# A change to a kernel

A Trainium2 kernel in Tile for eight cores. Each change is traced through the code before it is run; then its result is given, and at the end why.

## The inputs

From the reference program:

~~~python
kernel_name = 'mk_flamingo_gated_d1_seqx_r4_28e059'
~~~

The reference program's inputs, by name, type and shape, before any split over the cores:

~~~text
x: bfloat16 [16, 256, 512]
ctx_2048: bfloat16 [16, 256, 512]
g_xattn: bfloat16 [1]
g_ffn: bfloat16 [1]
L0_xattn_time_decay: bfloat16 [512]
L0_xattn_time_first: bfloat16 [512]
L0_ffn_router: bfloat16 [512, 8]
L0_ffn_w_up_gate: bfloat16 [8, 512, 704]
L0_ffn_w_down: bfloat16 [8, 352, 512]
L0_ffn_shared_w_up_gate: bfloat16 [512, 2816]
L0_ffn_shared_w_down: bfloat16 [1408, 512]
~~~

## The kernel

This version passes the check below.

~~~python
from concourse import bass, mybir
from concourse.masks import make_identity
from concourse.libnrt import TRN2_NUM_CORES_PER_NODE, PhysicalAddress, get_dma_mask_from_physical, logical_to_physical_core_id
AF = mybir.ActivationFunctionType
ALU = mybir.AluOpType
AX = mybir.AxisListType
F32 = mybir.dt.float32
BF = mybir.dt.bfloat16
U32 = mybir.dt.uint32
I32 = mybir.dt.int32
P = 128
D = 512
T = 256
E = 8
I = 352
J = 1408
CAP = 1280.0
SHIFT = 20.0
W = 130
NT = 15
NS = 11
NODE = TRN2_NUM_CORES_PER_NODE
def routes(node_id_4):
    phys = [logical_to_physical_core_id(lg, node_id_4, trn_type="TRN2") for lg in range(NODE)]
    return {phys[lg]: (lg % 8, phys[lg - lg % 8]) for lg in range(NODE)}
def input_shard_spec():
    c = ("core_a", "core_b", "hbm")
    return {"x": (c, None, None), "ctx_2048": (c, None, None)}
def kernel(tc, ins, outs):
    nc = tc.nc
    out = outs[0]
    pid = nc.partition_id()
    groups = [list(range(8))]
    with (
        tc.sbuf_pool(name="const", bufs=1) as cp,
        tc.sbuf_pool(name="wts", bufs=1) as wp,
        tc.sbuf_pool(name="wk", bufs=1) as sp,
        tc.sbuf_pool(name="wk2", bufs=2) as sp2,
        tc.sbuf_pool(name="wk4", bufs=3) as sp4,
        tc.psum_pool(name="ps", bufs=2) as pp,
    ):
        ep_cm = tc.sbuf_pool(name='early', bufs=1)
        ep = ep_cm.__enter__()
        x_sb = ep.tile([P, 4, D], BF, name="x_sb")
        v_sb = ep.tile([P, 4, D], BF, name="v_sb")
        td = cp.tile([P, 4], BF, name="td")
        tf = cp.tile([P, 4], BF, name="tf")
        gg = cp.tile([P, 2], BF, name="gg")
        rt = cp.tile([P, 4, E], BF, name="rt")
        for h in range(2):
            nc.sync.dma_start(out=x_sb[:, h, :], in_=ins["x"][0, h * P:(h + 1) * P, :])
        nc.sync.dma_start(out=td[:], in_=ins["L0_xattn_time_decay"][:].rearrange("(c p) -> p c", p=P))
        nc.sync.dma_start(out=tf[:], in_=ins["L0_xattn_time_first"][:].rearrange("(c p) -> p c", p=P))
        nc.sync.dma_start(out=x_sb[:, 2:4, :], in_=ins["x"][1].rearrange("(h p) d -> p h d", p=P))
        for b in range(2):
            nc.sync.dma_start(out=v_sb[:, 2 * b:2 * b + 2, :], in_=ins["ctx_2048"][b].rearrange("(h p) d -> p h d", p=P))
        nc.sync.dma_start(out=gg[:, 0:1], in_=ins["g_xattn"][:].unsqueeze(0).broadcast_to([P, 1]))
        nc.sync.dma_start(out=gg[:, 1:2], in_=ins["g_ffn"][:].unsqueeze(0).broadcast_to([P, 1]))
        nc.sync.dma_start(out=rt[:], in_=ins["L0_ffn_router"].rearrange("(c p) e -> p c e", p=P))
        wsu = wp.tile([P, 4, 2 * J], BF, name="wsu")
        for c in range(4):
            nc.sync.dma_start(out=wsu[:, c, :], in_=ins["L0_ffn_shared_w_up_gate"][c * P:(c + 1) * P, :])
        wsd = wp.tile([P, 11, D], BF, name="wsd")
        WU = 4 * 2 * I
        weu = wp.tile([P, E * WU], BF, name="weu")
        wed = wp.tile([P, E * 3 * D], BF, name="wed")
        xnd = nc.dram_tensor("xnd", [4 * P, D], BF)
        obuf = nc.dram_tensor("obuf", [NT * P, D], BF)
        loads = []
        for e in range(E):
            w3 = e * 3 * D
            for dst, src in ((weu[:, e * WU:(e + 1) * WU].rearrange("p (c m) -> p c m", c=4),
                              ins["L0_ffn_w_up_gate"][e].rearrange("(c p) m -> p c m", p=P)),
                             (wed[:, w3:w3 + 2 * D].rearrange("p (c d) -> p c d", c=2),
                              ins["L0_ffn_w_down"][e, 0:256, :].rearrange("(c p) d -> p c d", p=P)),
                             (wed[0:96, w3 + 2 * D:w3 + 3 * D], ins["L0_ffn_w_down"][e, 256:352, :])):
                loads.append(nc.sync.dma_start(out=dst, in_=src).ins)
        loads.append(nc.sync.dma_start(out=wsd[:], in_=ins["L0_ffn_shared_w_down"].rearrange("(c p) d -> p c d", p=P)).ins)
        nc.scalar.preload_act_table_set("natural_log_exp_and_others")
        nosync = mybir.DependencyInfo(mybir.DependencyClass.NoSync, mybir.DependencyReason.DATA)
        tp_cm = tc.sbuf_pool(name='tmp', bufs=2)
        tp = tp_cm.__enter__()
        zz = cp.tile([P, D], BF, name="zz")
        nc.vector.memset(zz[:], 0.0)
        idf = cp.tile([P, P], F32, name="idf")
        make_identity(nc, idf[:])
        idb = cp.tile([P, P], BF, name="idb")
        make_identity(nc, idb[:])
        epst = cp.tile([P, 1], F32, name="epst")
        nc.gpsimd.memset(epst[:], 1e-5)
        mh = cp.tile([P, 4], F32, name="mh")
        nc.gpsimd.memset(mh[:], -0.5)
        EEs = [tp.tile([P, 2, 2, 4, W], BF, name="EE") for b in range(2)]
        for EE in EEs:
            nc.gpsimd.memset(EE[:, :, :, :, 0:1], 0.0)
        ew = cp.tile([P, 4], F32, name="ew")
        nc.scalar.activation(ew[:], td[:], AF.Exp)
        nc.scalar.activation(ew[:], ew[:], AF.Exp, scale=-1.0)
        uab = cp.tile([P, 2, 4], F32, name="uab")
        nc.gpsimd.tensor_scalar(uab[:, 0, :], tf[:], -1.0, 0.0, op0=ALU.mult, op1=ALU.min)
        nc.gpsimd.tensor_scalar(uab[:, 1, :], tf[:], 0.0, None, op0=ALU.min)
        AB = cp.tile([P, 2, 4], F32, name="AB")
        ab_exp = nc.scalar.activation(AB[:], uab[:], AF.Exp)
        EW = ep.tile([P, 2, 4, W], F32, name="EW")
        for h in range(2):
            nc.gpsimd.tensor_copy(EW[:, h], ew[:].unsqueeze(2).broadcast_to([P, 4, W]))
            nc.gpsimd.memset(EW[:, h, :, 0:3 - h], 0.0)
        dg = ep.tile([P, 2, 4, P], BF, name="dg")
        for c in range(4):
            for j in range(2):
                nc.gpsimd.tensor_scalar(dg[:, j, c, :], idb[:], AB[:, j, c:c + 1], None, op0=ALU.mult)
        ltri = cp.tile([P, 8, 8], F32, name="ltri")
        nc.gpsimd.memset(ltri[:], 1.0)
        nc.gpsimd.affine_select(out=ltri[:], in_=ltri[:], pattern=[[1, 8], [-1, 8]], compare_op=ALU.is_gt,
                                fill=0.0, base=0, channel_multiplier=0)
        tri = cp.tile([P, P], BF, name="tri")
        nc.gpsimd.memset(tri[:], 1.0)
        nc.gpsimd.affine_select(out=tri[:], in_=tri[:], pattern=[[1, P]], compare_op=ALU.is_gt,
                                fill=0.0, base=0, channel_multiplier=-1)
        ones = cp.tile([P, P], BF, name="ones")
        nc.gpsimd.memset(ones[:], 1.0)
        iota8 = cp.tile([P, 8], F32, name="iota8")
        nc.gpsimd.iota(iota8[:], pattern=[[1, 8]], base=0, channel_multiplier=0, allow_small_or_imprecise_dtypes=True)
        iota16 = cp.tile([P, 16], F32, name="iota16")
        nc.gpsimd.iota(iota16[:], pattern=[[1, 16]], base=0, channel_multiplier=0, allow_small_or_imprecise_dtypes=True)
        iotap = cp.tile([P, 1], F32, name="iotap")
        nc.gpsimd.iota(iotap[:], pattern=[[0, 1]], base=0, channel_multiplier=1, allow_small_or_imprecise_dtypes=True)
        thr = cp.tile([P, 8, 4], F32, name="thr")
        nc.gpsimd.iota(thr[:], pattern=[[0, 8], [128, 4]], base=0, channel_multiplier=0, allow_small_or_imprecise_dtypes=True)
        ttc = cp.tile([P, 4, 2, 16], F32, name="ttc")
        nc.gpsimd.iota(ttc[:], pattern=[[1, 4], [0, 2], [0, 16]], base=0, channel_multiplier=0, allow_small_or_imprecise_dtypes=True)
        io1 = cp.tile([P, P], F32, name="io1")
        nc.gpsimd.iota(io1[:], pattern=[[1, P]], base=0, channel_multiplier=0, allow_small_or_imprecise_dtypes=True)
        iota128 = cp.tile([P, P], BF, name="iota128")
        nc.gpsimd.tensor_copy(iota128[:], io1[:])
        NX = 4
        Xb = [cp.tile([P, D], BF, name="Xb%d" % i) for i in range(NX)]
        for X in Xb:
            nc.gpsimd.memset(X[:], 0.0)
        x2 = sp.tile([P, 4, D], F32, name="x2")
        xnr = sp.tile([P, 4, D], BF, name="xnr")
        xnT = sp.tile([P, 4, 512], BF, name="xnT")
        lg = sp.tile([P, 4, E], F32, name="lg")
        hT = sp.tile([P, 11, 512], BF, name="hT")
        tg = cp.tile([P, 2], F32, name="tg")
        sync = mybir.DependencyInfo(mybir.DependencyClass.Sync, mybir.DependencyReason.DATA)
        def load_after(i, inst):
            tc.add_manual_dep(loads[i], inst.name, sync, reason="weights needed later")
        chain, pchain, achain = [], [], []
        def ordered(ch):
            def add(bi):
                if ch:
                    tc.add_manual_dep(bi.ins, ch[-1].name, nosync, reason="order of the WKV steps")
                ch.append(bi.ins)
                return bi
            return add
        dve, pool, act = ordered(chain), ordered(pchain), ordered(achain)
        achain.append(ab_exp.ins)
        last_exp = []
        warm = pp.tile([P, D], F32, name="warm", tag="pd")
        def keep_warm(n, after=None):
            for i in range(n):
                m = nc.tensor.matmul(warm[:], lhsT=zz[:, 0:P], rhs=zz[:], start=True, stop=True)
                if after is not None:
                    tc.add_manual_dep(m.ins, after.name, nosync, reason="between the WKV steps")
        mvs, rss, ks, vTs, vts, kTs, kms = [], [], [], [], [], {}, []
        for b in range(2):
            mvs.append(cp.tile([P, 2, 2], F32, name="mva%d" % b))
            rss.append(cp.tile([P, 2], F32, name="rsa%d" % b))
            ks.append(ks[0] if b else ep.tile([P, 2, D], F32, name="k_sb"))
            kms.append(cp.tile([P, 4], F32, name="km%d" % b))
            vTs.append(tp.tile([P, 4, T], BF, name="vs"))
        def ln_bn(b, h):
            st = sp2.tile([P, 6], F32, name="sta")
            dve(nc.vector.bn_stats(st[:], x_sb[:, 2 * b + h, :]))
            nc.vector.bn_aggr(mvs[b][:, h, :], st[:])
        def ln_rs(b):
            act(nc.scalar.activation(rss[b][:], mvs[b][:, :, 1], AF.Ln, bias=epst[:]))
            act(nc.scalar.activation(rss[b][:], rss[b][:], AF.Exp, scale=-0.5))
        def ln_k(b, h):
            dve(nc.vector.tensor_scalar(ks[b][:, h, :], x_sb[:, 2 * b + h, :], mvs[b][:, h, 0:1], rss[b][:, h:h + 1],
                                        op0=ALU.subtract, op1=ALU.mult))
        def ln_k_act(b, h):
            nm = sp2.tile([P, 1], F32, name="nma")
            dve(nc.vector.scalar_tensor_tensor(nm[:], mvs[b][:, h, 0:1], -1.0, rss[b][:, h:h + 1], op0=ALU.mult, op1=ALU.mult))
            act(nc.scalar.activation(ks[b][:, h, :], x_sb[:, 2 * b + h, :], AF.Identity, bias=nm[:], scale=rss[b][:, h:h + 1]))
        def v_t(b):
            vT = pp.tile([P, 4, T], BF, name="vT", tag="pa")
            for c in range(4):
                for h in range(2):
                    t = nc.tensor.transpose(vT[:, c, h * P:(h + 1) * P], v_sb[:, 2 * b + h, c * P:(c + 1) * P], idb[:])
            vts.append(vT)
            return t.ins
        def v_copy(b):
            act(nc.scalar.copy(vTs[b][:], vts[b][:]))
        def k_t(b):
            for cc in range(2):
                kTs[b, cc] = pp.tile([P, 2, 2, P], F32, name="kT", tag="pb" if b == 0 else "pc")
            for cc in range(2):
                for h in range(2):
                    for c2 in range(2):
                        c = 2 * cc + c2
                        t = nc.tensor.transpose(kTs[b, cc][:, c2, h, :], ks[b][:, h, c * P:(c + 1) * P], idf[:])
            return t.ins
        def k_max(b, cc):
            sl = slice(2 * cc, 2 * cc + 2)
            dve(nc.vector.tensor_reduce(kms[b][:, sl], kTs[b, cc][:].rearrange("p c h t -> p c (h t)"), axis=AX.X, op=ALU.max))
            dve(nc.vector.tensor_scalar(kms[b][:, sl], kms[b][:, sl], -1.0, SHIFT, op0=ALU.mult, op1=ALU.add))
        def k_exp(b, cc):
            for c2 in range(2):
                c = 2 * cc + c2
                last_exp.append(act(nc.scalar.activation(EEs[b][:, :, 0, c, 2:W], kTs[b, cc][:, c2], AF.Exp, bias=kms[b][:, c:c + 1])).ins)
        def wkv_ev(b, h):
            (dve if (b, h) == (0, 0) else pool)((nc.vector if (b, h) == (0, 0) else nc.gpsimd).tensor_mul(EEs[b][:, h, 1, :, 2:W], EEs[b][:, h, 0, :, 2:W], vTs[b][:, :, h * P:(h + 1) * P]))
        Ss, nds, xs, rs_ = {}, {}, {}, {}
        first_nd, first_xt, first_lp, up_mm = {}, {}, {}, []
        def wkv_scan(tt, a):
            b, h = tt // 2, tt % 2
            EE = EEs[b]
            src = EE[:, 0, a, :, 2:3] if h == 0 else Ss[tt - 1][:, a, :, W - 1:W]
            dve(nc.vector.tensor_copy(EE[:, h, a, :, 1:2], src))
            if a == 0:
                Ss[tt] = tp.tile([P, 2, 4, W], BF, name="S")
            S = Ss[tt]
            dve(nc.vector.tensor_tensor_scan(S[:, a].rearrange("p c t -> p (c t)"), EW[:, h].rearrange("p c t -> p (c t)"),
                                             EE[:, h, a].rearrange("p c t -> p (c t)"), 0.0, op0=ALU.mult, op1=ALU.add))
            ps = nds[tt, a] = pp.tile([P, D], F32, name="nd%d" % a, tag="pb")
            for c in range(4):
                m = nc.tensor.matmul(ps[:, c * P:(c + 1) * P], lhsT=S[:, a, c, 1:W - 1], rhs=dg[:, 0, c, :], start=True, stop=False)
                if c == 0:
                    first_nd[tt, a] = m.ins
                t = nc.tensor.matmul(ps[:, c * P:(c + 1) * P], lhsT=EE[:, h, a, c, 2:W], rhs=dg[:, 1, c, :], start=False, stop=True)
            if a == 0:
                r = rs_[tt] = tp.tile([P, D], F32, name="r")
                act(nc.scalar.activation(r[:], ps[:], AF.Ln))
                last_exp.append(act(nc.scalar.activation(r[:], r[:], AF.Exp, scale=-1.0)).ins)
            return t.ins
        def wkv_y(tt):
            r = rs_[tt]
            y = tp.tile([P, D], F32, name="y")
            dve(nc.vector.scalar_tensor_tensor(y[:], nds[tt, 1][:], tg[:, 0:1], r[:], op0=ALU.mult, op1=ALU.mult))
            if tt in (0, 3):
                dve(nc.vector.tensor_add(x2[:, tt, :], y[:], x_sb[:, tt, :]))
            else:
                pool(nc.gpsimd.tensor_add(x2[:, tt, :], y[:], x_sb[:, tt, :]))
        def wkv_bn(tt):
            mv = sp.tile([P, 1, 2], F32, name="mvb%d" % tt)
            st = sp2.tile([P, 6], F32, name="stb")
            dve(nc.vector.bn_stats(st[:], x2[:, tt, :]))
            dve(nc.vector.bn_aggr(mv[:, 0, :], st[:]))
            rs = sp.tile([P, 1], F32, name="rsb%d" % tt)
            dve(nc.vector.tensor_scalar_add(rs[:], mv[:, 0, 1:2], 1e-5))
            pool(nc.gpsimd.tensor_tensor(rs[:], rs[:], mh[:, 0:1], op=ALU.pow))
            xs[tt] = (mv, rs)
        def wkv_fin(tt):
            mv, rs = xs[tt]
            if tt in (0, 1, 3):
                xn = dve(nc.vector.tensor_scalar(xnr[:, tt, :], x2[:, tt, :], mv[:, 0, 0:1], rs[:], op0=ALU.subtract, op1=ALU.mult))
                if tt == 3:
                    load_after(3 * 5, xn.ins)
            else:
                nm = sp2.tile([P, 1], F32, name="nmb")
                dve(nc.vector.scalar_tensor_tensor(nm[:], mv[:, 0, 0:1], -1.0, rs[:], op0=ALU.mult, op1=ALU.mult))
                act(nc.scalar.activation(xnr[:, tt, :], x2[:, tt, :], AF.Identity, bias=nm[:], scale=rs[:]))
            nc.gpsimd.dma_start(out=xnd[tt * P:(tt + 1) * P, :], in_=xnr[:, tt, :])
            xT = pp.tile([P, 4, P], BF, name="xT", tag="pa")
            for c in range(4):
                m = nc.tensor.transpose(xT[:, c, :], xnr[:, tt, c * P:(c + 1) * P], idb[:])
                if c == 0:
                    first_xt[tt] = m.ins
            nc.scalar.copy(xnT[:, :, tt * P:(tt + 1) * P], xT[:])
            lp = pp.tile([P, E], F32, name="lp", tag="pa")
            for c in range(4):
                m = nc.tensor.matmul(lp[:], lhsT=xnT[:, c, tt * P:(tt + 1) * P], rhs=rt[:, c, :], start=(c == 0), stop=(c == 3))
                if c == 0:
                    first_lp[tt] = m.ins
            nc.vector.tensor_copy(lg[:, tt, :], lp[:])
        tail, down = ordered([]), ordered([])
        def shared_up(tt, groups=((0, 4), (4, 4), (8, 3))):
            for j0, n in groups:
                gp = pp.tile([P, 4, P], F32, name="gp", tag="pc")
                up = pp.tile([P, 4, P], F32, name="up", tag="pd")
                for dst, off in ((gp, 0), (up, J)):
                    for j in range(n):
                        for c in range(4):
                            m = nc.tensor.matmul(dst[:, j, :], lhsT=wsu[:, c, off + (j0 + j) * P:off + (j0 + j + 1) * P],
                                             rhs=xnT[:, c, tt * P:(tt + 1) * P], start=(c == 0), stop=(c == 3))
                            up_mm.append(m.ins)
                late = tt == 0 or (tt == 1 and j0 < 8)
                if late:
                    gc = sp.tile([P, 4, P], BF, name="gc%d_%d" % (tt, j0))
                    nc.scalar.copy(gc[:, 0:n, :], gp[:, 0:n, :])
                    gp = gc
                sg = sp2.tile([P, 4, P], BF, name="sg")
                si = nc.scalar.activation(sg[:, 0:n, :], gp[:, 0:n, :], AF.Silu)
                for le in last_exp[-1:]:
                    tc.add_manual_dep(si.ins, le.name, mybir.DependencyInfo(mybir.DependencyClass.NoSync, mybir.DependencyReason.DATA),
                                  reason="one activation table switch")
                hs = hT[:, j0:j0 + n, tt * P:(tt + 1) * P]
                if tt < 2:
                    nc.scalar.copy(hs, up[:, 0:n, :])
                    nc.gpsimd.tensor_mul(hs, sg[:, 0:n, :], hs)
                else:
                    m = nc.vector.tensor_mul(hs, sg[:, 0:n, :], up[:, 0:n, :])
                    if tt == 3 and j0 < 8:
                        tail(m)
                    tc.add_manual_dep(m.ins, xi_done[0].name, nosync, reason="the routed tiles wait for the slots")
        def shared_down(tt, dst, cols=slice(0, D)):
            dp = pp.tile([P, D], F32, name="dp", tag="pb")
            js = list(range(4)) + [8, 9, 10] + list(range(4, 8))
            for j in js:
                m = nc.tensor.matmul(dp[:, cols], lhsT=hT[:, j, tt * P:(tt + 1) * P], rhs=wsd[:, j, cols], start=(j == js[0]), stop=(j == js[-1]))
                if tt == 3:
                    down(m)
            if dst is not None:
                tail(nc.vector.scalar_tensor_tensor(dst, dp[:, cols], tg[:, 1:2], x2[:, tt, cols], op0=ALU.mult, op1=ALU.add))
            return dp
        keep_warm(10)
        ln_bn(0, 0)
        ln_bn(0, 1)
        ln_rs(0)
        ln_k_act(0, 1)
        ln_k(0, 0)
        k_t(0)
        t = v_t(0)
        keep_warm(6, t)
        ln_bn(1, 0)
        ln_bn(1, 1)
        v_copy(0)
        ln_rs(1)
        for cc in range(2):
            k_max(0, cc)
            k_exp(0, cc)
        ln_k_act(1, 0)
        ln_k_act(1, 1)
        t = wkv_scan(0, 0)
        k_t(1)
        v_t(1)
        keep_warm(2, t)
        tq = cp.tile([P, 2], F32, name="tq")
        dve(nc.vector.tensor_scalar(tq[:], gg[:], 15.0, -15.0, op0=ALU.min, op1=ALU.max))
        act(nc.scalar.activation(tq[:], tq[:], AF.Exp, scale=2.0))
        v_copy(1)
        wkv_ev(0, 0)
        t = wkv_scan(0, 1)
        keep_warm(15, t)
        dve(nc.vector.tensor_scalar_add(tq[:], tq[:], 1.0))
        k_max(1, 0)
        k_exp(1, 0)
        dve(nc.vector.reciprocal(tq[:], tq[:]))
        dve(nc.vector.tensor_scalar(tg[:], tq[:], -2.0, 1.0, op0=ALU.mult, op1=ALU.add))
        wkv_ev(0, 1)
        wkv_y(0)
        wkv_bn(0)
        k_max(1, 1)
        k_exp(1, 1)
        wkv_fin(0)
        wkv_scan(1, 0)
        wkv_scan(1, 1)
        wkv_ev(1, 0)
        wkv_scan(2, 0)
        wkv_y(1)
        wkv_scan(2, 1)
        wkv_ev(1, 1)
        wkv_bn(1)
        wkv_scan(3, 0)
        wkv_fin(1)
        wkv_y(2)
        wkv_scan(3, 1)
        wkv_bn(2)
        wkv_y(3)
        wkv_fin(2)
        wkv_bn(3)
        wkv_fin(3)
        tp_cm.__exit__(None, None, None)
        ep_cm.__exit__(None, None, None)
        xi_done = []
        rp_cm = tc.sbuf_pool(name='rcv', bufs=1)
        rp = rp_cm.__enter__()
        m8 = sp.tile([P, 4, 8], F32, name="m8")
        i8 = sp.tile([P, 4, 8], U32, name="i8")
        TX = sp.tile([P, 4, 2, 3, 8], BF, name="TX")
        A = TX[:, :, :, 2, :]
        As = sp.tile([P, 4, 8], BF, name="As")
        C = sp.tile([P, 4, 8], F32, name="C")
        pr = sp.tile([P, 4, 2, 8], F32, name="pr")
        rk = sp.tile([P, 4, 2], F32, name="rk")
        P1 = sp.tile([P, 4, 2, P], BF, name="P1")
        cnt = sp.tile([P, 8], F32, name="cnt")
        ix = pp.tile([P, 3, 8], F32, name="ix", tag="pb")
        for t0, t1 in ((0, 2), (2, 4)):
            n = t1 - t0
            g = slice(t0, t1)
            for tt in range(t0, t1):
                nc.vector.max(m8[:, tt, :], lg[:, tt, :])
                nc.vector.max_index(i8[:, tt, :], m8[:, tt, :], lg[:, tt, :])
            nc.vector.tensor_tensor(A[:, g], iota8[:].unsqueeze(1).unsqueeze(1).broadcast_to([P, n, 2, 8]),
                                    i8[:, g, 0:2].unsqueeze(3).broadcast_to([P, n, 2, 8]), op=ALU.is_equal)
            nc.vector.tensor_add(As[:, g], A[:, g, 0, :], A[:, g, 1, :])
            cps = pp.tile([P, 3, 8], F32, name="cps", tag="pa")
            for i, tt in enumerate(range(t0, t1)):
                for t2 in range(tt):
                    nc.tensor.matmul(cps[:, i, :], lhsT=ones[:], rhs=As[:, t2, :], start=(t2 == 0), stop=False)
                nc.tensor.matmul(cps[:, i, :], lhsT=tri[:], rhs=As[:, tt, :], start=(tt == 0), stop=True)
            if t1 == 4:
                for tt in range(4):
                    nc.tensor.matmul(cps[:, 2, :], lhsT=ones[:], rhs=As[:, tt, :], start=(tt == 0), stop=(tt == 3))
            nc.vector.tensor_scalar(TX[:, g, :, 0, :], A[:, g], iotap[:], None, op0=ALU.mult)
            nc.vector.tensor_tensor(TX[:, g, :, 1, :], A[:, g], ttc[:, g, :, 0:8], op=ALU.mult)
            nc.vector.tensor_mul(pr[:, g], A[:, g], cps[:, 0:n, :].unsqueeze(2).broadcast_to([P, n, 2, 8]))
            nc.vector.tensor_reduce(rk[:, g], pr[:, g], axis=AX.X, op=ALU.add)
            for tt in range(t0, t1):
                for k in range(2):
                    nc.vector.tensor_scalar(P1[:, tt, k, :], iota128[:], rk[:, tt, k:k + 1], None, op0=ALU.is_equal)
                    nc.tensor.matmul(ix[:], lhsT=P1[:, tt, k, :], rhs=TX[:, tt, k], start=(tt + k == 0), stop=(tt + k == 4))
            nc.vector.tensor_copy(C[:, g], cps[:, 0:n, :])
            if t1 == 4:
                nc.vector.tensor_copy(cnt[:], cps[:, 2, :])
        def slot_tokens(ix, n, name):
            xa = sp.tile([P, 8], F32, name="xa" + name)
            xb = sp.tile([P, 8], F32, name="xb" + name)
            xl = sp.tile([P, 8], F32, name="xl" + name)
            xi = sp.tile([P, 8], I32, name="xi" + name)
            nc.vector.tensor_copy(xl[:, 0:n], ix[:, 0])
            nc.vector.scalar_tensor_tensor(xa[:, 0:n], ix[:, 1], 128.0, xl[:, 0:n], op0=ALU.mult, op1=ALU.add)
            nc.vector.tensor_scalar(xb[:, 0:n], ix[:, 2], -65536.0, 65536.0, op0=ALU.mult, op1=ALU.add)
            return nc.vector.tensor_add(xi[:, 0:n], xa[:, 0:n], xb[:, 0:n]), xi
        last, xi_a = slot_tokens(ix, 8, "a")
        xi_done.append(last.ins)
        g4 = sp.tile([P, 8, 3], F32, name="g4")
        nt = sp.tile([P, 8], F32, name="nt")
        nc.vector.tensor_tensor(g4[:], cnt[:].unsqueeze(2).broadcast_to([P, 8, 3]), thr[:, :, 1:4], op=ALU.is_gt)
        nc.vector.tensor_reduce(nt[:], g4[:], axis=AX.X, op=ALU.add)
        tm = sp.tile([P, 8, 8], F32, name="tm")
        nc.vector.tensor_mul(tm[:], ltri[:], nt[:].unsqueeze(1).broadcast_to([P, 8, 8]))
        tb = sp.tile([P, 8], F32, name="tb")
        nc.vector.tensor_reduce(tb[:], tm[:], axis=AX.X, op=ALU.add)
        nc.vector.tensor_scalar_add(tb[:], tb[:], 8.0)
        te = sp.tile([P, 8], F32, name="te")
        nc.vector.tensor_add(te[:], tb[:], nt[:])
        ge = sp.tile([P, 16, 8], F32, name="ge")
        nc.vector.tensor_tensor(ge[:], te[:].unsqueeze(1).broadcast_to([P, 16, 8]),
                                iota16[:].unsqueeze(2).broadcast_to([P, 16, 8]), op=ALU.is_le)
        et = sp.tile([P, 16], F32, name="et")
        nc.vector.tensor_reduce(et[:], ge[:], axis=AX.X, op=ALU.add)
        eti = sp.tile([P, 16], I32, name="eti")
        nc.vector.tensor_single_scalar(eti[:, 0:15], et[:, 0:15], 7.0, op=ALU.min)
        nc.vector.tensor_copy(eti[:, 15:16], te[:, 7:8])
        gj = sp.tile([P, 4, 2, 3], F32, name="gj")
        jj = sp.tile([P, 4, 2], F32, name="jj")
        rp_ = sp.tile([P, 4, 2], F32, name="rp_")
        nc.vector.tensor_tensor(gj[:], rk[:].unsqueeze(3).broadcast_to([P, 4, 2, 3]),
                                thr[:, :, 1:4].rearrange("p (a b) c -> p a b c", b=2), op=ALU.is_ge)
        nc.vector.tensor_reduce(jj[:], gj[:], axis=AX.X, op=ALU.add)
        nc.vector.scalar_tensor_tensor(rp_[:], jj[:], -128.0, rk[:], op0=ALU.mult, op1=ALU.add)
        tx = sp.tile([P, 8], F32, name="tx")
        nc.vector.scalar_tensor_tensor(tx[:], tb[:], -1.0, iota8[:], op0=ALU.add, op1=ALU.subtract)
        tl = sp.tile([P, 4, 2], F32, name="tl")
        nc.vector.tensor_mul(pr[:], A, tx[:].unsqueeze(1).unsqueeze(1).broadcast_to([P, 4, 2, 8]))
        nc.vector.tensor_reduce(tl[:], pr[:], axis=AX.X, op=ALU.add)
        nc.vector.tensor_mul(tl[:], tl[:], gj[:, :, :, 0])
        nc.vector.tensor_add(tl[:], tl[:], jj[:])
        nc.vector.tensor_tensor(tl[:], tl[:], i8[:, :, 0:2], op=ALU.add)
        slo = sp.tile([P, 4, 2], I32, name="slo")
        nc.vector.scalar_tensor_tensor(slo[:], tl[:], 128.0, rp_[:], op0=ALU.mult, op1=ALU.add)
        T1 = sp.tile([P, 4, 2, 3, 7], BF, name="T1")
        nc.vector.tensor_tensor(T1[:, :, :, 2, :], iota16[:, 8:15].unsqueeze(1).unsqueeze(1).broadcast_to([P, 4, 2, 7]),
                                tl[:].unsqueeze(3).broadcast_to([P, 4, 2, 7]), op=ALU.is_equal)
        nc.vector.tensor_scalar(T1[:, :, :, 0, :], T1[:, :, :, 2, :], iotap[:], None, op0=ALU.mult)
        nc.vector.tensor_tensor(T1[:, :, :, 1, :], T1[:, :, :, 2, :], ttc[:, :, :, 0:7], op=ALU.mult)
        P2 = rp.tile([P, 4, 2, P], BF, name="P2")
        def extra_slots():
            ix2 = pp.tile([P, 3, 7], F32, name="ix2", tag="pa")
            for tt in range(4):
                for k in range(2):
                    nc.vector.tensor_scalar(P2[:, tt, k, :], iota128[:], rp_[:, tt, k:k + 1], None, op0=ALU.is_equal)
                    nc.tensor.matmul(ix2[:], lhsT=P2[:, tt, k, :], rhs=T1[:, tt, k], start=(tt + k == 0), stop=(tt + k == 4))
            return slot_tokens(ix2, 7, "b")[1]
        def rows(t):
            xi = xi_a[:, t:t + 1] if t < 8 else xi_b[0][:, t - 8:t - 7]
            X = Xb[t % NX]
            g = nc.gpsimd.indirect_dma_start(out=X[:], out_offset=None, in_=xnd[:, :],
                                             in_offset=bass.IndirectOffsetOnAxis(xi, 0),
                                             bounds_check=4 * P - 1, oob_is_err=False)
            if t in (2, 4, 5):
                load_after(3 * {2: 6, 4: 7, 5: 8}[t], g.ins)
        def stage_x(t, st):
            if t < NS:
                rows(t)
            st["e"] = t if t < 8 else nc.tensor.value_load(eti[0:1, t:t + 1], min_val=0, max_val=7)
            X = Xb[t % NX]
            xp = pp.tile([P, 4, P], BF, name="xp", tag="pa")
            for c in range(4):
                nc.tensor.transpose(xp[:, c, :], X[:, c * P:(c + 1) * P], idb[:])
            st["XT"] = XT = sp4.tile([P, 4, P], BF, name="XT")
            nc.vector.tensor_copy(XT[:], xp[:])
        def cols(e, size, off, n):
            return slice(e * size + off, e * size + off + n) if isinstance(e, int) else bass.ds(e * size + off, n)
        def stage_gu(st):
            e, XT = st["e"], st["XT"]
            gp = pp.tile([P, I], F32, name="gp", tag="pc")
            up = pp.tile([P, I], F32, name="up", tag="pd")
            for dst, off in ((gp, 0), (up, I)):
                for c in range(4):
                    nc.tensor.matmul(dst[:], lhsT=XT[:, c, :], rhs=weu[:, cols(e, WU, c * 2 * I + off, I)], start=(c == 0), stop=(c == 3))
            sg = sp4.tile([P, I], BF, name="sgr")
            nc.scalar.activation(sg[:], gp[:], AF.Silu)
            st["hE"] = hE = sp4.tile([P, I], BF, name="hE")
            nc.vector.tensor_mul(hE[:], sg[:], up[:])
        def stage_t(st):
            hE = st["hE"]
            hp = pp.tile([P, 3, P], BF, name="hp", tag="pa")
            for j in range(3):
                n = 128 if j < 2 else 96
                nc.tensor.transpose(hp[:n, j, :], hE[:, j * P:j * P + n], idb[:])
            st["hX"] = hX = sp4.tile([P, 3, P], BF, name="hX")
            nc.vector.tensor_copy(hX[:, 0:2], hp[:, 0:2])
            st["copy"] = nc.vector.tensor_copy(hX[:96, 2], hp[:96, 2]).ins
        def stage_d(t, st):
            e, hX = st["e"], st["hX"]
            dp = pp.tile([P, D], F32, name="dp", tag="pb")
            for j in range(3):
                n = 128 if j < 2 else 96
                nc.tensor.matmul(dp[:], lhsT=hX[:n, j, :], rhs=wed[:n, cols(e, 3 * D, j * D, D)], start=(j == 0), stop=(j == 2))
            O = sp4.tile([P, D], BF, name="O")
            nc.scalar.copy(O[:], dp[:])
            nc.sync.dma_start(out=obuf[t * P:(t + 1) * P, :], in_=O[:])
        def steps(t0, t1, i, st):
            if t0 <= i < t1:
                st[i] = {}
                stage_x(i, st[i])
            if t0 <= i - 1 < t1:
                stage_gu(st[i - 1])
            if t0 <= i - 2 < t1:
                stage_t(st[i - 2])
            if t0 <= i - 3 < t1:
                stage_d(i - 3, st[i - 3])
        def routed(t0, t1):
            st = {}
            for i in range(t0, t1 + 3):
                steps(t0, t1, i, st)
        def capacity():
            allc = sp.tile([P, 8, 8], F32, name="allc")
            with tc.collective(replica_groups=groups, shared_outs=[allc[:]], sems=1) as cc:
                (recv,) = cc.sems
                inc = cc.remote_dma_broadcast_einops(allc[:], cnt[:], remote_sem=recv, repeat="R p f -> S p R f")
                cc.wait_inc(recv, inc, acquire=[allc[:]])
            gm = sp.tile([P, 8, 8], F32, name="gm")
            nc.vector.tensor_mul(gm[:], allc[:].rearrange("p r e -> p e r"),
                                 ltri[:, bass.ds(pid, 1), :].broadcast_to([P, 8, 8]))
            G = sp.tile([P, 8], F32, name="G")
            nc.vector.tensor_reduce(G[:], gm[:], axis=AX.X, op=ALU.add)
            val = sp.tile([P, 4, 8], F32, name="val")
            nc.vector.tensor_add(val[:], C[:], G[:].unsqueeze(1).broadcast_to([P, 4, 8]))
            nc.vector.tensor_single_scalar(val[:], val[:], CAP, op=ALU.is_lt)
            w = sp.tile([P, 4, 2], F32, name="w")
            dl = sp.tile([P, 4], F32, name="dl")
            nc.vector.tensor_sub(dl[:], m8[:, :, 0], m8[:, :, 1])
            nc.scalar.activation(dl[:], dl[:], AF.Tanh, scale=0.5)
            nc.vector.tensor_scalar(w[:, :, 0], dl[:], 0.5, 0.5, op0=ALU.mult, op1=ALU.add)
            nc.vector.tensor_scalar(w[:, :, 1], dl[:], -0.5, 0.5, op0=ALU.mult, op1=ALU.add)
            vk = sp.tile([P, 4, 2], F32, name="vk")
            nc.vector.tensor_mul(pr[:], A[:], val[:].unsqueeze(2).broadcast_to([P, 4, 2, 8]))
            nc.vector.tensor_reduce(vk[:], pr[:], axis=AX.X, op=ALU.add)
            nc.vector.tensor_mul(w[:], w[:], vk[:])
            nc.vector.tensor_scalar(w[:], w[:], tg[:, 1:2], None, op0=ALU.mult)
            return w
        xi_b = []
        st = {}
        shared_up(0)
        shared_up(1)
        shared_up(2)
        for m, k in ((first_nd[1, 0], 3), (first_nd[1, 1], 14), (first_nd[2, 0], 26), (first_nd[2, 1], 47), (first_xt[1], 81),
                     (first_nd[3, 0], 92), (first_nd[3, 1], 98), (first_xt[2], 141)):
            tc.add_manual_dep(m, up_mm[k].name, nosync, reason="the scan takes that long")
        for i in range(NS):
            if i == 1:
                shared_up(3, ((8, 3),))
            if i == 3:
                xi_b.append(extra_slots())
                w = capacity()
            if i == 10:
                shared_down(0, x2[:, 0, 0:D // 2], slice(0, D // 2))
            steps(0, NS, i, st)
        ntot = nc.values_load(eti[0:1, 15:16], min_val=0, max_val=NT)
        ov = out.rearrange("(r b) (h p) d -> p r (b h) d", r=8, p=P)
        H = D // 2
        A_, B_, F_ = slice(0, H), slice(H, D), slice(0, D)
        units = [(0, F_), (1, F_), (2, F_), (3, A_), (3, B_)]
        every = [rp.tile([P, 8, cs.stop - cs.start], BF, name="every%d" % u) for u, (tt, cs) in enumerate(units)]
        same = routes(0) == routes(1)
        with tc.collective(replica_groups=groups, shared_outs=[t[:] for t in every], sems=len(units)) as cc:
            O2 = {}
            def choices(tt, tiles):
                for k in range(2):
                    O2[tt, k] = rp.tile([P, D], BF, name="O%d_%d" % (tt, k))
                    nc.gpsimd.indirect_dma_start(out=O2[tt, k][:], out_offset=None, in_=obuf[0:tiles * P, :],
                                                 in_offset=bass.IndirectOffsetOnAxis(slo[:, tt, k:k + 1], 0),
                                                 bounds_check=tiles * P - 1, oob_is_err=False)
            def add(tt, k, cs=F_, dst=None):
                if dst is None:
                    dst = x2[:, tt, cs]
                return tail(nc.vector.scalar_tensor_tensor(dst, O2[tt, k][:, cs], w[:, tt, k:k + 1], x2[:, tt, cs], op0=ALU.mult, op1=ALU.add))
            def final(tt, cs):
                dp = shared_down(tt, None, cs)
                tail(nc.vector.scalar_tensor_tensor(O2[tt, 1][:, cs], dp[:, cs], tg[:, 1:2], x2[:, tt, cs], op0=ALU.mult, op1=ALU.add))
            def store(u, own, part=None):
                tt, cs = units[u]
                if u == 0:
                    nc.sync.dma_start(out=ov[:, :, tt, part], in_=every[u][:, :, part])
                elif own:
                    nc.sync.dma_start(out=ov[:, 0, tt, cs], in_=O2[tt, 1][:, cs])
                else:
                    nc.sync.dma_start(out=ov[:, 1:, tt, cs], in_=every[u][:, 1:, :])
            def send(u):
                for arm in tc.SwitchCoreId([mybir.EngineType.Pool], n=NODE if same else 4 * NODE):
                    me = arm.pa.phys
                    rank, root = routes(arm.node_id_4 & 1)[me]
                    pa = PhysicalAddress.from_phys(root)
                    mask = get_dma_mask_from_physical(me, root)
                    if rank or u == 0:
                        cc.remote_dma(every[u][:, rank, :], O2[units[u][0], 1][:, units[u][1]], remote_sem=cc.sems[u], pid=pa.pnc,
                                      routing_id=pa.rid, dma_engine_mask=mask)
                    if rank == 0:
                        phys = {r: p for p, (r, q) in routes(arm.node_id_4 & 1).items() if q == root}
                        n = sum(bin(get_dma_mask_from_physical(phys[r], root)).count("1") for r in range(u > 0, 8))
                        cc.wait_inc(cc.sems[u], n, acquire=[every[u][:]])
            choices(0, 8)
            for t in range(NS, NT):
                rows(t)
            for i in range(NS, NS + 3):
                steps(0, NS, i, st)
            m = add(0, 0)
            tc.add_manual_dep(m.ins, st[NS - 1]["copy"].name, nosync, reason="the tiles come first")
            add(0, 1, A_, O2[0, 1][:, A_])
            add(0, 1, B_)
            final(0, B_)
            with tc.If(ntot > NS):
                routed(NS, NS + 1)
                with tc.If(ntot > NS + 1):
                    routed(NS + 1, NT)
            for tt in range(1, 4):
                choices(tt, NT)
            shared_down(1, x2[:, 1, :])
            add(1, 0)
            add(1, 1, dst=O2[1, 1][:])
            shared_down(2, x2[:, 2, :])
            add(2, 0)
            add(2, 1, dst=O2[2, 1][:])
            shared_up(3, ((0, 4),))
            add(3, 0)
            add(3, 1)
            shared_up(3, ((4, 4),))
            for cs in (A_, B_):
                final(3, cs)
            for u in range(5):
                send(u)
            with tc.If(pid < 1):
                store(0, False, A_)
                store(1, True)
                store(0, False, B_)
                for u, own in ((1, False), (2, False), (2, True), (3, True), (4, True), (3, False), (4, False)):
                    store(u, own)
        rp_cm.__exit__(None, None, None)
~~~

## The check

Each version is built for the chip and then run in the instruction-level simulator with its race detector on. The run must end, and the outputs must be finite and agree with the reference within bounds. A version can fail by a data race, a semaphore race, a deadlock, NaN or inf, wrong values, a read of memory that it has not written, or a refusal by the build. The simulator fills memory that was never written with NaN and refuses most reads of bytes that still belong to an earlier tile. Tile gives a tile its slot at its first write; tiles of one tag take their slots in the order in which the code first writes them, while other ready work may be reordered; a deadlock over slots is found when the kernel is built. The race detector takes semaphore waits and drains, with what follows from them, as order. Queue order serves between TensorE's matmuls and transposes, except in the row-tile case below; on another engine it does not order a compute instruction's write after an earlier compute instruction's read, whatever the distance. It also counts as data races, when nothing orders them, two engines on one PSUM bank and 32-partition quadrant, reads included; two matmuls from different row tiles of one tiling mode into one bank and quadrant; and two Pool instructions in which different Q7 cores both read or both write the same 16 partitions, the cores being counted from each operand's start partition. A wait on an engine's compute instruction covers its earlier compute instructions. Most reads of SBUF or PSUM bytes last written under another tensor's name are refused, padding included.

## Change 1, to the kernel above

~~~diff
--- before.py
+++ after.py
@@ -18,7 +18,7 @@
 SHIFT = 20.0
 W = 130
 NT = 15
-NS = 11
+NS = 10
 NODE = TRN2_NUM_CORES_PER_NODE
 def routes(node_id_4):
     phys = [logical_to_physical_core_id(lg, node_id_4, trn_type="TRN2") for lg in range(NODE)]
@@ -579,7 +579,7 @@
             if i == 3:
                 xi_b.append(extra_slots())
                 w = capacity()
-            if i == 10:
+            if i == 9:
                 shared_down(0, x2[:, 0, 0:D // 2], slice(0, D // 2))
             steps(0, NS, i, st)
         ntot = nc.values_load(eti[0:1, 15:16], min_val=0, max_val=NT)
~~~

### Trace

1. The diff by hunk.
- Hunk 1: `NS` goes from 11 to 10. It reaches `stage_x` (`if t < NS: rows(t)`), the loop `for i in range(NS)`, `for t in range(NS, NT): rows(t)`, `for i in range(NS, NS + 3)`, `st[NS - 1]["copy"]`, `If(ntot > NS)`, and both `routed` calls. Touched: `Xb[0..3]`, `obuf`, tags pa to pd.
- Hunk 2: the early half of `shared_down(0, ...)` moves from trip 10 to trip 9. Touched: tag "pb", `x2[:, 0, 0:256]`, the chains `tail` and `down`.

2. Hunk 2 first. With `NS` = 10 the last trip is i = 9, so the call still runs once, just before the last `steps`. The "pb" order is `stage_d(5)`, the shared `dp`, `stage_d(6)`; each is freed by its own evacuation (`nc.scalar.copy(O[:], dp[:])` or the `tail` operation). `hT` for tt 0 was emitted by `shared_up(0)` before the loop. This operation remains first in `tail`, so no chain runs backwards, and the slot suspicion closes.

3. Pipeline trips. i = 0: `stage_x(0)`. i = 5: x(5), gu(4), t(3), d(2). i = 9: x(9), gu(8), t(7), d(6). After the block opens, i = 10: gu(9), t(8), d(7); i = 11: t(9), d(8); i = 12: d(9). `st[9]["copy"]` is therefore set at i = 11, before `tc.add_manual_dep(m.ins, st[NS - 1]["copy"].name, ...)` uses it. `xi_b` is filled at i = 3, before `rows(8)`.

4. Do five early gathers fit four X buffers? `rows(10..14)` goes to `Xb[2], Xb[3], Xb[0], Xb[1], Xb[2]`. Tile 14 lands on tile 10's buffer before `stage_x(10)` inside the If. With 11 there were four gathers on four distinct buffers. Empty slots get index 65536 from `-65536.0, 65536.0`, beyond `bounds_check=4 * P - 1`, and with `oob_is_err=False` they leave the row alone. Thus tile 10 is damaged only if tile 14 holds tokens, meaning ntot = 15. Over 1024 choices that needs seven extra tiles, such as seven experts above 128; a real fault, but tied to the data.

5. What does `choices(0, 8)` read? It is written before `for i in range(NS, NS + 3)` and gathers from `in_=obuf[0:tiles * P, :]`, rows 0 to 1023, at `slo[:, 0, k]`. Writers of `obuf` are `nc.sync.dma_start(out=obuf[t * P:(t + 1) * P, :], in_=O[:])` in `stage_d(t)`. With 11 trips, the last one ran d(7), so all eight base tiles preceded the gather. With 10 trips, the last runs d(6): rows 0 to 895 are written and rows 896 to 1023 come only from d(7) at i = 10, after the gather in the code.

6. Does anything move d(7) ahead? Tile takes dependencies from the order of the code, so the gather's read followed by the write of tile 7 is a write-after-read: the write waits for the gather. The scheduler's freedom does not reverse that. The Trainium skill (DMA page) says an earlier DMA's data is guaranteed only by its completion semaphore; here the wait points the other way.

7. Are those rows addressed? `slo` is `128 * tl + rp_`, and for rank below 128 `tl` is the expert index, as `gj` is zero. Among the 128 tokens of tt 0 every rank is below 128, since each token adds at most one to an expert. Every one choosing expert 7 therefore has a slot in 896 to 1023, inside `bounds_check=1023`. With 256 choices among eight experts, some such token is nearly certain on the eight cores.

8. What is in those rows? `obuf` is a `nc.dram_tensor` with no other writer, so the simulator holds NaN there. The gather carries it to `O2[0, k]`, and `add(0, 0)` multiplies it by `w` and adds it to `x2`; a zero weight does not remove NaN. The wide AP itself is no refusal: `choices(tt, NT)` covers rows of skipped tiles too, so the addressed values decide.

9. Rank of faults. The `Xb[2]` overlap needs ntot = 15 and gives finite wrong rows. The gather of tile 7 before its write happens on every schedule and comes earlier. It is an ordered read, so not a race, and no cycle appears. The forecast is NaN through `O2[0, k]` into the accumulation; a report as an unwritten read is the nearest alternative.

Verdict before the run: it produces NaN or inf (chance of passing: 3 in 100).

### Result

The version produced NaN or inf.

~~~text
concourse.bass_interp.WorkerFailure: Worker process crashed during simulation: 1 (exit code 1), 2 (exit code 1), 3 (exit code 1), 4 (exit code 1), 5 (exit code 1), 6 (exit code 1), 7 (exit code 1), 8 (exit code 1)
Worker 1 raised bass_rust.NonfiniteError: obuf has 7168 nan elements, 10.9375% of the runs that the gather moves
(The other workers' errors are in this exception's `raised`, and on stderr.)
~~~

## Trying a fix

Step 5 already found this: 7168 elements of `obuf` are 14 rows of 512, or 10.9375% of the 128 rows gathered by `choices(0, 8)`, and tile 7 is not yet written there. The gather belongs after `stage_d(7)`. Step 4's shared `Xb[2]` needs a fifth buffer too.

~~~diff
--- before.py
+++ after.py
@@ -134,5 +134,5 @@
         iota128 = cp.tile([P, P], BF, name="iota128")
         nc.gpsimd.tensor_copy(iota128[:], io1[:])
-        NX = 4
+        NX = 5
         Xb = [cp.tile([P, D], BF, name="Xb%d" % i) for i in range(NX)]
         for X in Xb:
@@ -626,9 +626,10 @@
                         n = sum(bin(get_dma_mask_from_physical(phys[r], root)).count("1") for r in range(u > 0, 8))
                         cc.wait_inc(cc.sems[u], n, acquire=[every[u][:]])
-            choices(0, 8)
             for t in range(NS, NT):
                 rows(t)
             for i in range(NS, NS + 3):
                 steps(0, NS, i, st)
+                if i == 10:
+                    choices(0, 8)
             m = add(0, 0)
             tc.add_manual_dep(m.ins, st[NS - 1]["copy"].name, nosync, reason="the tiles come first")
~~~

At i = 10 `stage_d(7)` writes the last base tile, so the gather that follows waits for all eight and still precedes `add(0, 0)`. With `NX` at 5, tiles 10 to 14 take five distinct buffers. The fifth costs 1024 bytes per partition; a sum of the tiles gives about 210528 of roughly 212992 bytes while `early` and `tmp` are open. That narrow total is the main risk; the slot order of the tags is unchanged. Chance of passing: 87 in 100.

The patched version passed the check.

The pass confirms that `choices(0, 8)` is safe once `stage_d(7)` stands before it; the patched version was not run on a chip. `NS = 10` stays. The gather gives up its place ahead of trip 10. The sentence on the 128 rows is loose: `choices(0, 8)` makes two gathers of 128 rows each, and the percentage is of one of them. No run tested the move or `NX = 5` alone, and "needs a fifth buffer" is too strong: gathering tile 14 after `stage_x(10)` would also do. The 210528 bytes are a hand sum; the build shows only that the tiles fit.

## Why change 1 failed

The rule that decides the case is that Tile derives dependencies from traced accesses in code order: a store traced after a gather of the same rows waits for that gather, and never supplies it. The rule comes from Tile's dependency tracking. Before the change, trip i = 10 stood ahead of `choices(0, 8)` and stored tile 7.

A chip would be harmed too (not run): the same order fetches whatever DRAM held, and `add` puts it into the output with weight `w`.

The trace in hindsight. Step 5 decided it by counting `stage_d` trips. Step 7's "nearly certain" was a guess about the data; the 14 rows settle it for worker 1, while the other workers' errors are not shown.

Step 9 is false in its place: "NaN through `O2[0, k]` into the accumulation". The message stops at the gather and names `obuf`, before any add. Step 8 has the same slip where it lets `add(0, 0)` multiply the NaN. Step 1 is wrong that hunk 2 touches the chain `down`: `shared_down` calls `down(m)` only under `if tt == 3`, and here tt is 0. Nothing in the verdict rests on that.

The second fault, step 4's `Xb[2]` shared by tiles 10 and 14, counts correctly, but no message shows it. The patched version lacks it: with five buffers, `rows(10..14)` use `Xb[0]` to `Xb[4]`, one each.

To carry over. When a pipeline's trip count changes, recount which tiles its last stage has stored by the time a later gather is traced, since Tile orders a read before a write that stands after it.
